# Row-maximum pass moved from one batch ahead to two batches ahead of the attention scores, with projection, stack refill and router scheduling shifted to match

A Trainium2 kernel in raw Bass, reviewed for correctness before it was run.

## The reference

~~~python
import numpy as np
import jax
import jax.numpy as jnp
def _softmax(x, axis=-1):
    return jax.nn.softmax(x, axis=axis)
def _gelu(x):
    return jax.nn.gelu(x, approximate=True)
def _silu(x):
    return jax.nn.silu(x)
def _sigmoid(x):
    return jax.nn.sigmoid(x)
def _layernorm(x, axis=-1, eps=1e-05):
    m = jnp.mean(x, axis=axis, keepdims=True)
    v = jnp.var(x, axis=axis, keepdims=True)
    return (x - m) / jnp.sqrt(v + eps)
def _scatter_add(tgt, idx, src, axis=0):
    return tgt.at[idx].add(src)
def _segment_sum(src, seg, n):
    return jax.ops.segment_sum(src, seg, n)
kernel_name = 'mk_recurrent_d1_jaxref_r8_281d79'
def setup_inputs(seed: int=0):
    np.random.seed(seed)
    _w = jnp.asarray
    def _L0_attn_setup():
        import math
        import jax, jax.numpy as jnp
        import numpy as np
        E = 128
        H = 16
        DH = E // H
        R = 8
        ALPHA = 16
        LORA_S = ALPHA / R
        def build_slopes(h):
            start = 2 ** (-2 ** (-(math.log2(h) - 3)))
            return jnp.asarray([start * start ** i for i in range(h)], dtype=jnp.float32)
        def _lora(x, W, A, Bm):
            return x @ W.T + x @ Bm.T @ A.T * LORA_S
        key = jax.random.key(seed)
        ks = jax.random.split(key, 12)
        B, T = (2, 256)
        x = jax.random.normal(ks[0], (B, T, E), dtype=jnp.float32)
        def lin(k):
            return jax.random.normal(k, (E, E), dtype=jnp.float32) / math.sqrt(E)
        inp = {'x': x, 'Wq': lin(ks[1]), 'Aq': jax.random.normal(ks[2], (E, R)) * 0.01, 'Bq': jax.random.normal(ks[3], (R, E)) * 0.01, 'Wk': lin(ks[4]), 'Ak': jax.random.normal(ks[5], (E, R)) * 0.01, 'Bk': jax.random.normal(ks[6], (R, E)) * 0.01, 'Wv': lin(ks[7]), 'Av': jax.random.normal(ks[8], (E, R)) * 0.01, 'Bv': jax.random.normal(ks[9], (R, E)) * 0.01, 'Wp': lin(ks[10])}
        return inp
    _L0_attn_in = _L0_attn_setup()
    def _L0_ffn_setup():
        import jax, jax.numpy as jnp
        import numpy as np
        E, D, H = (8, 128, 512)
        B, S = (4, 512)
        TEMPERATURE = 1.0
        key = jax.random.key(seed)
        ks = jax.random.split(key, 7)
        sc = 0.02
        return {'x': jax.random.normal(ks[0], (B, S, D), dtype=jnp.float32), 'W1': jax.random.normal(ks[1], (E, D, H), dtype=jnp.float32) * sc, 'b1': jax.random.normal(ks[2], (E, H), dtype=jnp.float32) * sc, 'W2': jax.random.normal(ks[3], (E, H, D), dtype=jnp.float32) * sc, 'b2': jax.random.normal(ks[4], (E, D), dtype=jnp.float32) * sc, 'Wr': jax.random.normal(ks[5], (D, E), dtype=jnp.float32) * sc, 'br': jax.random.normal(ks[6], (E,), dtype=jnp.float32) * sc}
    _L0_ffn_in = _L0_ffn_setup()
    _d = {'L0_attn_x': _L0_attn_in['x'], 'L0_attn_Wq': _L0_attn_in['Wq'], 'L0_attn_Aq': _L0_attn_in['Aq'], 'L0_attn_Bq': _L0_attn_in['Bq'], 'L0_attn_Wk': _L0_attn_in['Wk'], 'L0_attn_Ak': _L0_attn_in['Ak'], 'L0_attn_Bk': _L0_attn_in['Bk'], 'L0_attn_Wv': _L0_attn_in['Wv'], 'L0_attn_Av': _L0_attn_in['Av'], 'L0_attn_Bv': _L0_attn_in['Bv'], 'L0_attn_Wp': _L0_attn_in['Wp'], 'L0_ffn_W1': _L0_ffn_in['W1'], 'L0_ffn_b1': _L0_ffn_in['b1'], 'L0_ffn_W2': _L0_ffn_in['W2'], 'L0_ffn_b2': _L0_ffn_in['b2'], 'L0_ffn_Wr': _L0_ffn_in['Wr'], 'L0_ffn_br': _L0_ffn_in['br']}
    _x0 = _d['L0_attn_x']
    _d['L0_attn_x'] = jax.random.normal(jax.random.fold_in(jax.random.key(seed), 1), (16, 256, 128), dtype=_x0.dtype)
    del _x0
    return _d
def reference(L0_attn_x, L0_attn_Wq, L0_attn_Aq, L0_attn_Bq, L0_attn_Wk, L0_attn_Ak, L0_attn_Bk, L0_attn_Wv, L0_attn_Av, L0_attn_Bv, L0_attn_Wp, L0_ffn_W1, L0_ffn_b1, L0_ffn_W2, L0_ffn_b2, L0_ffn_Wr, L0_ffn_br):
    def _L0_attn_ref(x, Wq, Aq, Bq, Wk, Ak, Bk, Wv, Av, Bv, Wp):
        import math
        import jax, jax.numpy as jnp
        import numpy as np
        E = 128
        H = 16
        DH = E // H
        R = 8
        ALPHA = 16
        LORA_S = ALPHA / R
        def build_slopes(h):
            start = 2 ** (-2 ** (-(math.log2(h) - 3)))
            return jnp.asarray([start * start ** i for i in range(h)], dtype=jnp.float32)
        def _lora(x, W, A, Bm):
            return x @ W.T + x @ Bm.T @ A.T * LORA_S
        B, T, _ = x.shape
        slopes = build_slopes(H)
        q = _lora(x, Wq, Aq, Bq).reshape(B, T, H, DH).transpose(0, 2, 1, 3)
        k = _lora(x, Wk, Ak, Bk).reshape(B, T, H, DH).transpose(0, 2, 1, 3)
        v = _lora(x, Wv, Av, Bv).reshape(B, T, H, DH).transpose(0, 2, 1, 3)
        s = jnp.einsum('bhqd,bhkd->bhqk', q, k) / math.sqrt(DH)
        i = jnp.arange(T, dtype=jnp.float32)[:, None]
        j = jnp.arange(T, dtype=jnp.float32)[None, :]
        alibi = slopes[:, None, None] * (i - j)
        mask = jnp.triu(jnp.full((T, T), -jnp.inf, dtype=jnp.float32), 1)
        s = s + alibi[None] + mask
        p = jax.nn.softmax(s, axis=-1)
        o = jnp.einsum('bhqk,bhkd->bhqd', p, v).transpose(0, 2, 1, 3).reshape(B, T, E)
        return o @ Wp.T
    def _L0_ffn_ref(x, W1, b1, W2, b2, Wr, br):
        import jax, jax.numpy as jnp
        import numpy as np
        E, D, H = (8, 128, 512)
        B, S = (4, 512)
        TEMPERATURE = 1.0
        routing_logits = (x @ Wr + br) / TEMPERATURE
        routing_probs = jax.nn.softmax(routing_logits, axis=-1)
        indices = jnp.argmax(routing_probs, axis=-1)
        out = jnp.zeros_like(x)
        num_experts = W1.shape[0]
        for i in range(num_experts):
            mask = (indices == i).astype(x.dtype)[..., None]
            xi = x * mask
            h = jax.nn.relu(xi @ W1[i] + b1[i])
            out = out + (h @ W2[i] + b2[i])
        return out
    x = L0_attn_x
    xn = _layernorm(x, axis=-1)
    s = _L0_attn_ref(xn, L0_attn_Wq, L0_attn_Aq, L0_attn_Bq, L0_attn_Wk, L0_attn_Ak, L0_attn_Bk, L0_attn_Wv, L0_attn_Av, L0_attn_Bv, L0_attn_Wp)
    g = _silu(_L0_ffn_ref(xn, L0_ffn_W1, L0_ffn_b1, L0_ffn_W2, L0_ffn_b2, L0_ffn_Wr, L0_ffn_br))
    x = x + s * g
    return x
_drawn_inputs = setup_inputs
def setup_inputs(seed=0):
    import zlib
    import numpy as np
    out = dict(_drawn_inputs(seed))
    spreads = {}
    factors = {'L0_attn_Wq': 4.934,
     'L0_attn_Aq': 8.0,
     'L0_attn_Bq': 8.0,
     'L0_attn_Wk': 4.923,
     'L0_attn_Ak': 8.0,
     'L0_attn_Bk': 8.0,
     'L0_attn_Wv': 3.215,
     'L0_attn_Av': 8.0,
     'L0_attn_Bv': 8.0,
     'L0_attn_Wp': 3.233,
     'L0_ffn_W1': 5.006,
     'L0_ffn_b1': 8.0,
     'L0_ffn_W2': 4.081,
     'L0_ffn_b2': 5.131,
     'L0_ffn_Wr': 4.564,
     'L0_ffn_br': 8.0}
    for name, (base, spread) in spreads.items():
        noise = np.random.default_rng([zlib.crc32(name.encode()), seed]).standard_normal(out[name].shape)
        drawn = base * np.exp(spread * noise) if base else spread * noise
        out[name] = jnp.asarray(drawn.astype(out[name].dtype))
    for name, factor in factors.items():
        out[name] = (out[name] * factor).astype(out[name].dtype)
    return out
~~~

## The kernel before

This version passed the check below.

Parts that the change does not touch are left out, as marked.

~~~python
from contextlib import ExitStack
import numpy as np
import concourse.bass as bass
import concourse.mybir as mybir
F32 = mybir.dt.float32
BF16 = mybir.dt.bfloat16
I32 = mybir.dt.int32
U32 = mybir.dt.uint32
ALU = mybir.AluOpType
ACT = mybir.ActivationFunctionType
AX = mybir.AxisListType
P = 128
NB, T, D = 16, 256, 128
NT = NB * T // P
H, DH = 16, 8
NP = H // 2
BLK = 64
NBLK = T // BLK
RANK = 8
LORA_SCALE = 16 / RANK
E, HID = 8, 512
VL = BLK
NC_H = HID // P
W2, NB1, CROW = HID, HID + NC_H * D, HID + NC_H * D + NC_H
WB = CROW + D
SLOT_TILES = (NB * T + E * (P - 1)) // P
SLOT_ROWS = (SLOT_TILES + 3) // 4 * 4
EPS = 1e-5
LN_GROUPS = (slice(0, 4), slice(4, 16), slice(16, NT))
NEG = -1e30
PLACES_BOTH = ((2,), (5,), ())
PLACES_Q = ((0, 1), (3,), (4,))
PLACES_K = ((3, 4), (0,), (1,))
COPIES = [len(both) + len(q) + len(k) for both, q, k in zip(PLACES_BOTH, PLACES_Q, PLACES_K)]
PART_BUFS = 4
ROW_STEP = 8
CONST_SLOT, MAX_SLOT = 6, 7
FIRST_MAX, MAX_STEP = ROW_STEP + MAX_SLOT, 2 * ROW_STEP
MAX_PARTS = 4
HALF = 64
STACKS = 4
XT = ((0, 1), (1, 2)) + tuple((b, b + 2) for b in range(2, NB, 2))
NX = len(XT)
XT_OF = {b: m for m, (b0, b1) in enumerate(XT) for b in range(b0, b1)}
NORM_VEC, NORM_ACT = (0, 1), (2, 4, 5)
NORM_POOL = tuple(n for n in range(NT) if n not in NORM_VEC + NORM_ACT)
UNITS = ([(3, (p, p + 1)) for p in range(0, NP, 2)] + [(2, (p, p + 1)) for p in range(0, NP, 2)]
         + [(1, tuple(range(p, p + 4))) for p in (0, 4)] + [(0, tuple(range(NP)))])
NU = len(UNITS)
GROUPS = ((0, 1, 2), (3, 4, 5), (6, 7, 8), (9, 10), (), ())
NG = len(GROUPS)
LAST_MAX = 3
BURSTS = GROUPS[0:4]
NPV = len(BURSTS)
BURST_OF = {u: n for n, units in enumerate(BURSTS) for u in units}
BURST_AT = {1: 0, 2: 1, 3: 2, 4: 3}
PROBS = 8
AHEAD = 3
TURN_O, VALUES_OF, TURN_BACK, PROJECT, TURN_MAX, OUT, KEEP_O = 0, 4, 4, 4, 4, 5, 5
ROWS_TURN = 3 * NG + 2
TILE_OFFSETS = (2, 3, 5, 6)
TURNS = [ROWS_TURN + t // 4 * NG + TILE_OFFSETS[t % 4] for t in range(SLOT_TILES + 1)]
PLACES = [divmod(g, NG) for g in TURNS]
TILES_AT = {place: (t,) for t, place in enumerate(PLACES)}
QUADS = (SLOT_TILES + 3) // 4
ROWS_PLACE = divmod(ROWS_TURN, NG)
TURN_AT = {PLACES[4 * q - 2]: q for q in range(1, QUADS)} | {ROWS_PLACE: 0}
FETCH_AT = {divmod(ROWS_TURN - 3 + n, NG): (2 * n, 2 * n + 1) for n in range(4)}
FETCH_AT |= {divmod(TURNS[t - 8] + (1 if TURNS[t - 8] % NG == 0 else 0), NG): (t,) for t in range(8, SLOT_TILES)}
EXPERT_AT = {(0, g): g for g in range(NG)} | {(1, 1): 6, (1, 2): 7}
KEEP_ROWS_AT = {(0, 1): 0, (0, 2): 1, (0, 4): 2, (1, 2): 3}
K_ON_ACT = 2
CROW_AT = (2, 0)
CROW_SPREAD_AT = (2, 1)
FIRST_WEIGHTS_AT = (3, 2)
XT_AT = {(0, 3): (5,), (0, 4): (6, 7), (0, 5): (8,)}
LOGITS_AT = {divmod(i * NG + g + 1, NG): ms for (i, g), ms in XT_AT.items()}
CHOOSE_AT, COUNT_AT, RANK_AT, SEGMENTS_AT, SLOTS_AT = (1, 0), (1, 1), (1, 2), (1, 3), (1, 4)
TILE_HOT_AT = (1, 4)
ROW_HOT_AT = {(1, 5): (0, 1), (2, 0): (2,), (2, 1): (3,)}
IDS_AT, TILE_EXPERTS_AT = (2, 4), (2, 2)
BETWEEN_AT = (SEGMENTS_AT, TILE_EXPERTS_AT)
PROJECT_FIRST = {8: 2}
TURN_FIRST = {5: 2}
XT_LATE = (3, 4)
SQUARED = range(16, 24)
MOMENTS_LATE = range(24, NT)
CHUNK = 4
CHUNKS = NT // CHUNK
FIRST_LOAD = TURNS[-1] + 2
LOAD_AT = {divmod(FIRST_LOAD + c, NG): c for c in range(CHUNKS)}
GATE_AT = {divmod(FIRST_LOAD + 2 + c, NG): c for c in range(CHUNKS)}
PRODUCT_AT = {divmod(i * NG + g + 1, NG): c for (i, g), c in GATE_AT.items()}
GATED_AT = {max(divmod(i * NG + g + 1, NG), (2 * c + 3, 0)): c for (i, g), c in PRODUCT_AT.items() if c < CHUNKS - 1}
POOL_ADDS = 4
STORE_AT = {divmod(i * NG + g + 2, NG): c for (i, g), c in GATED_AT.items()}
def bank_uses():
    vec, act = [], []
    for b in range(2):
        act.append(("xT", b))
        vec.append(("qk", b))
    act.append(("v", 0))
    for u in range(NU):
        vec.append(("max", 0, u))
        if u in PROJECT_FIRST:
            vec.append(("qk", PROJECT_FIRST[u]))
        if u in TURN_FIRST:
            act.append(("xT", TURN_FIRST[u]))
    vec += [("logits", 0), ("logits", 1)]
    act.append(("nmax", 0))
    for m in XT_LATE:
        act.append(("xT", m))
        vec.append(("logits", m - 1))
    vec.append(("logits", XT_LATE[-1]))
    for i in range(NB):
        for g, units in enumerate(GROUPS):
            for u in units:
                act.append(("scores", i, u))
                if i + 1 < NB:
                    vec.append(("max", i + 1, u))
            if i > 0 and g == TURN_O:
                vec.append(("o_tok", i - 1))
            if i + 1 < NB and g == VALUES_OF:
                act.append(("v", i + 1))
            if i > 0 and g == TURN_BACK:
                act.append(("o2T", i - 1))
            if i + AHEAD < NB and g == PROJECT:
                vec.append(("qk", i + AHEAD))
            if i + 1 < NB and g == TURN_MAX:
                act.append(("nmax", i + 1))
            act += [("xT", m) for m in XT_AT.get((i, g), ())]
            vec += [("logits", m) for m in LOGITS_AT.get((i, g), ())]
            if i > 0 and g == OUT:
                act.append(("s", i - 1))
            if (i, g) == COUNT_AT:
                act.append(("counts",))
            if (i, g) == RANK_AT:
                vec.append(("rank",))
            if (i, g) == IDS_AT:
                vec.append(("ids",))
            if (i, g) == CROW_AT:
                vec.append(("crow",))
# ... lines 143 to 154 left out
VEC, ACTS = bank_uses()
def program(nc, x, w_dense, lora, br, b1, w_experts, const_f32, const_bf16, const_rows, zero_rows, out):
    x_tiles = x.rearrange("b (j p) d -> p (b j) d", p=P)
    out_tiles = out.rearrange("b (j p) d -> p (b j) d", p=P)
    xn_dram = nc.dram_tensor("normalised_rows", [NT * P, D], F32).ap()
    xn_tiles = xn_dram.rearrange("(n p) d -> p n d", p=P)
    y_dram = nc.dram_tensor("expert_rows", [(NT + SLOT_ROWS) * P, D], F32).ap()
# ... lines 162 to 164 left out
    with ctx:
        def sb(name, shape, dt=F32):
            return ctx.enter_context(nc.sbuf_tensor(name, shape, dt))
        def sem(name):
            return ctx.enter_context(nc.semaphore(name))
        banks = [ctx.enter_context(nc.psum_tensor(f"bank{i}", [P, 512], F32)) for i in range(8)]
# ... lines 171 to 266 left out
        S = {n: sem(n) for n in names}
# ... lines 268 to 286 left out
        def wait_act_emptied(eng, *key):
            k, use = ACTS[key]
            eng.wait_ge(act_empty[k], use + 1)
        def store_q(eng, b, part):
            eng.wait_ge(S[f"part{part + 1}_done"], b + 1)
            for c in PLACES_Q[part]:
                eng.dma_start(q_all[c::ROW_STEP, b % STACKS], parts[:, b % PART_BUFS, part, 0]).then_inc(S[f"q{part + 1}_out{b % PART_BUFS}"], 16)
        def store_k(eng, b, part):
            eng.wait_ge(S[f"part{part + 1}_done"], b + 1)
            for c in PLACES_K[part]:
                eng.dma_start(k_all[c::ROW_STEP, b % STACKS], parts[:, b % PART_BUFS, part, 1]).then_inc(S[f"q{part + 1}_out{b % PART_BUFS}"], 16)
        def load_const_rows(eng, c, s0, s1):
            for j in range(2):
# ... lines 300 to 303 left out
        def _(sp):
# ... lines 305 to 311 left out
            load_x(2, 8, 16)
            def clear_max_rows(b):
                wait_act_emptied(sp, "scores", b - STACKS, NU - 1)
                sp.dma_start(q_all[FIRST_MAX::MAX_STEP, b % STACKS], zero_rows.rearrange("x (p t) -> x p t", p=NP)).then_inc(S[f"max_zeroed{b % 2}"], 16)
            def store_both(b, part):
                sp.wait_ge(S[f"part{part + 1}_done"], b + 1)
                for c in PLACES_BOTH[part]:
                    sp.dma_start(qk_all[c::ROW_STEP, b % STACKS].rearrange("x p s t -> x p (s t)"),
                                 parts[:, b % PART_BUFS, part].rearrange("p s t -> p (s t)")).then_inc(S[f"q{part + 1}_out{b % PART_BUFS}"], 16)
            def load_max_rows(b):
                wait_act_emptied(sp, "nmax", b)
                sp.dma_start(q_all[FIRST_MAX::MAX_STEP, b % STACKS], nmaxT[b % 2][:, :]).then_inc(S[f"max_in{b % 2}"], 16)
            def keep_rows(c):
                if c == 0:
                    sp.wait_ge(S["xn_vec"], len(NORM_VEC))
                    sp.wait_ge(S["xn_act"], len(NORM_ACT))
                sp.wait_ge(S["xn_pool"], len([n for n in NORM_POOL if n < 8 * (c + 1)]))
                sp.dma_start(xn_tiles[:, 8 * c:8 * (c + 1), :], xn_all[:, 8 * c:8 * (c + 1), :]).then_inc(S["rows_kept"], 16)
            for b in range(AHEAD):
                for part in range(3):
                    store_both(b, part)
                    store_q(sp, b, part)
                    if b >= K_ON_ACT:
                        store_k(sp, b, part)
                if b == 0:
                    load_x(3, 16, 24)
                    load_x(4, 24, 32)
                    load_const_rows(sp, 1, 1, 2)
                if b == 1:
                    load_const_rows(sp, 2, 2, STACKS)
            load_max_rows(0)
            def load_expert(e):
                sp.dma_start(w_all[:, e, 0:NB1], w_experts[e]).then_inc(S["experts_in"], 16)
            def load_y(c):
                if c == 0:
                    for r in range(3):
                        sp.wait_ge(S[f"y_out{r}"], 16 * (SLOT_TILES // 3))
                tiles = slice(CHUNK * c, CHUNK * (c + 1))
                sp.dma_start(y_tok[:, tiles, :], y_tiles[:, tiles, :]).then_inc(S[f"gathered{c}"], 16)
            def store_out(c):
                if c < POOL_ADDS:
                    sp.wait_ge(S["added"], c + 1)
                else:
                    sp.wait_ge(S["added_vec"], c + 1 - POOL_ADDS)
                tiles = slice(CHUNK * c, CHUNK * (c + 1))
                sp.dma_start(out_tiles[:, tiles, :], y_tok[:, tiles, :]).then_inc(S["stored"], 16)
            for i in range(NB):
                for g in range(NG):
                    if i > 0 and g < 3 and i + 2 < NB:
                        if g == 0 and i + 2 >= STACKS:
                            clear_max_rows(i + 2)
                        store_both(i + 2, g)
                        store_q(sp, i + 2, g)
                        store_k(sp, i + 2, g)
                    if g == TURN_MAX + 1:
                        if i + 1 < NB:
                            load_max_rows(i + 1)
                    if (i, g) in EXPERT_AT:
                        load_expert(EXPERT_AT[i, g])
                    if (i, g) in KEEP_ROWS_AT:
                        keep_rows(KEEP_ROWS_AT[i, g])
                    if (i, g) in LOAD_AT:
                        load_y(LOAD_AT[i, g])
                    if (i, g) in STORE_AT:
                        store_out(STORE_AT[i, g])
            for c in range(CHUNKS - 1):
                if c not in STORE_AT.values() or [at for at, n in STORE_AT.items() if n == c][0] >= (NB, 0):
                    store_out(c)
# ... lines 380 to 385 left out
        def _(pool):
# ... lines 387 to 391 left out
            for r in range(2):
                pool.memset(nmax[r][:, :, :, :], 0.0).then_inc(S["nmax_zero"], 1)
            def third_part(b):
                r = b % PART_BUFS
                wait(pool, f"q3_out{r}", 16 * COPIES[2] * (b // PART_BUFS))
# ... lines 397 to 432 left out
            for n in (6, 7, 8, 9, 10, 11):
                normalise(n)
            pool.wait_ge(S["sums_done"], len(SQUARED))
            pool.tensor_scalar(sums[:, 1, :], sums[:, 0, :], -1.0 / D, None, ALU.mult).then_inc(S["means_done"], 1)
            for c in (1, 4):
                pool.tensor_scalar(stats[:, SQUARED.start:SQUARED.stop, c], sums[:, 0, :], 1.0 / D, None, ALU.mult).then_inc(S["means_kept"], 1)
            pool.memset(stats[:, SQUARED.start:SQUARED.stop, 5], 0.0).then_inc(S["means_kept"], 1)
            third_part(2)
            for n in range(12, 16):
                normalise(n)
            pool.wait_ge(S["nmr_done"], 3)
            for n in NORM_POOL:
                if n >= 16:
                    normalise(n)
            for i in range(NB):
                for g, units in enumerate(GROUPS):
                    if g == PROJECT + 1 and i + AHEAD < NB:
                        third_part(i + AHEAD)
                    if (i, g) == TILE_HOT_AT:
                        tile_numbers()
                    for t in FETCH_AT.get((i, g), ()):
                        if units:
                            wait_act_full(pool, "scores", i, units[-(t % 2) if t < 8 else 0])
                        fetch_rows(t)
                    for t in TILES_AT.get((i, g), ()):
# ... lines 458 to 462 left out
        def _(act):
# ... lines 464 to 480 left out
            def normalise(n):
                act.wait_ge(S["nmr_done"], 1 if n < 4 else 2)
                act.activation(xn_all[:, n, :], x_all[:, n, :], ACT.Identity, bias=nmr[:, n:n + 1], scale=rstd[:, n:n + 1]).then_inc(S["xn_act"], 1)
            def keep_xT(m):
                b0, b1 = XT[m]
                bank, emptied = wait_act_full(act, "xT", m)
                act.activation(xnT_all[:, b0:b1, :].rearrange("p b t -> p (b t)"), bank[:, 0:(b1 - b0) * T], ACT.Copy).then_inc(emptied, 1)
            def first_part(b):
                r = b % PART_BUFS
                bank, _ = wait_vec_full(act, "qk", b)
                wait(act, f"q1_out{r}", 16 * COPIES[0] * (b // PART_BUFS))
                act.activation(parts[:, r, 0], bank[:, :].rearrange("p (s t) -> p s t", s=2), ACT.Copy).then_inc(S["part1_done"], 1)
            def second_part(b):
                r = b % PART_BUFS
                wait_vec_emptied(act, "qk", b)
                wait(act, f"q2_out{r}", 16 * COPIES[1] * (b // PART_BUFS))
                act.activation(parts[:, r, 1], rem[:, b % 2], ACT.Copy).then_inc(S["part2_done"], 1)
            def keep_v(b):
# ... lines 499 to 505 left out
                last.then_inc(emptied, 1)
            def max_rows(b):
                r = b % 2
                wait(act, f"max_in{r}", 16 * (b // 2))
                bank, emptied = wait_act_full(act, "nmax", b)
                act.activation(nmaxT[r][:, :], bank[0:2 * MAX_PARTS * NP, 0:T], ACT.Copy).then_inc(emptied, 1)
            def counts():
# ... lines 513 to 536 left out
            for n in SQUARED:
                row_sum(n)
            first_part(2)
            second_part(2)
            for n in SQUARED[0:4]:
                row_square(n)
            max_rows(0)
            for n in SQUARED[4:]:
                row_square(n)
            for m in XT_LATE:
                keep_xT(m)
            deviation(2)
            act.activation(ln[:, 7, 0:1], ln[:, 4, 0:1], ACT.Exp, scale=-1.0)
            def out_o2T(b):
                bank, emptied = wait_act_full(act, "o2T", b)
                if b > 0:
                    wait_act_full(act, "s", b - 1)
                act.activation(o2T[:, :], bank[:, 0:2 * P], ACT.Copy).then_inc(emptied, 1)
            def out_s(b):
                bank, emptied = wait_act_full(act, "s", b)
                act.activation(s_all[:, 2 * b:2 * b + 2, :], bank[:, 0:2 * D].rearrange("p (j d) -> p j d", d=D), ACT.Copy, scale=0.5).then_inc(emptied, 1)
# ... lines 558 to 577 left out
            def keep_o(b):
                act.wait_ge(S["pv_ps"], (b + 1) * NPV)
                if b > 0:
                    wait_vec_full(act, "o_tok", b - 1)
                act.activation(oT[:, :], pv_bank[:, :], ACT.Copy).then_inc(S["oT_done"], 1)
            for i in range(NB):
                for g, units in enumerate(GROUPS):
                    for u in units:
# ... lines 586 to 588 left out
                            act.wait_ge(S["pv_ps"], (m - PROBS) // NU * NPV + BURST_OF[(m - PROBS) % NU] + 1)
                        bank, emptied = wait_act_full(act, "scores", i, u)
                        act.activation(probs[:, m % PROBS, 0:w], bank[:, 0:w], ACT.Exp).then_inc(emptied, 1)
                    if i + 1 < NB and g == VALUES_OF:
                        keep_v(i + 1)
                    if i > 0 and g == TURN_BACK:
                        out_o2T(i - 1)
                    if i + AHEAD < NB and g == PROJECT:
                        first_part(i + AHEAD)
                    if i + 1 < NB and g == TURN_MAX:
                        max_rows(i + 1)
                    if g == KEEP_O:
                        keep_o(i)
                    if i + AHEAD < NB and g == PROJECT + 1:
                        second_part(i + AHEAD)
                    if i > 0 and g == OUT:
                        out_s(i - 1)
                    if (i, g) == FIRST_WEIGHTS_AT:
                        act.wait_ge(S["tile_expert_done"], 1)
                        act.wait_ge(S["b1_done"], 1)
# ... lines 609 to 629 left out
        def _(dve):
            seq = [0]
            def then(ins):
                seq[0] += 1
                ins.then_inc(S["dve_seq"], 1)
                dve.wait_ge(S["dve_seq"], seq[0])
            def moments(c, n0, n1):
                dve.wait_ge(S[f"x_in{c}"], 16)
                for n in range(n0, n1):
                    last = dve.bn_stats(stats[:, n, :], x_all[:, n, :])
                return last
            def unit_max(b, u):
                n, pairs, ln_u = lens(u)
                bank, emptied = wait_vec_full(dve, "max", b, u)
                dve.tensor_reduce(row_max[b % 2][:, n, pairs[0]:pairs[-1] + 1],
                                  bank[:, 0:ln_u * len(pairs)].rearrange("p (c k) -> p c k", k=ln_u), AX.X, ALU.max).then_inc(emptied, 1)
            def between(group, k):
                if group == 1 and k in (1, 4, 7):
# ... lines 648 to 672 left out
            def normalise(n):
                dve.tensor_scalar(xn_all[:, n, :], x_all[:, n, :], rstd[:, n:n + 1], nmr[:, n:n + 1], ALU.mult, ALU.add).then_inc(S["xn_vec"], 1)
            def remainder(b):
                r = b % 2
                bank, emptied = wait_vec_full(dve, "qk", b)
                dve.wait_ge(S["part1_done"], b + 1)
                wait(dve, "part3_done", b - 1)
# ... lines 680 to 697 left out
            statistics(1)
            def max_parts(b, n):
                r = b % 2
                if n == 0:
                    for u in range(NU):
                        wait_vec_emptied(dve, "max", b, u)
                    if b >= 2:
                        wait_act_full(dve, "nmax", b - 2)
                    dve.wait_ge(S["nmax_zero"], 2)
                    dve.tensor_scalar(nmax[r][:, :, 0, :], row_max[r][:, :, :], -1.0, None, ALU.mult).then_inc(S["nmax1"], 1)
                if n == 1:
                    dve.wait_ge(S["nmax1"], b + 1)
                    dve.scalar_tensor_tensor(nmax_rem[:, :, :], row_max[r][:, :, :], -1.0, nmax[r][:, :, 0, :],
                                             ALU.mult, ALU.subtract).then_inc(S["nmax_r"], 1)
                if n == 2:
                    dve.wait_ge(S["nmax_r"], b + 1)
                    dve.tensor_copy(nmax[r][:, :, 1, :], nmax_rem[:, :, :]).then_inc(S["nmax2"], 1)
                if n == 3:
                    dve.wait_ge(S["nmax2"], b + 1)
                    dve.tensor_tensor(nmax[r][:, :, 2, :], nmax_rem[:, :, :], nmax[r][:, :, 1, :], ALU.subtract).then_inc(S["nmax3"], 1)
            shape = [P, NT, E]
            m3 = [rt[:, c, :].rearrange("p (n e) -> p n e", e=E) for c in range(3)]
            iota3 = iota8.unsqueeze(1).to_broadcast(shape)
            def keep_logits(m):
                b0, b1 = XT[m]
                tiles = slice(2 * b0, 2 * b1)
                bank, emptied = wait_vec_full(dve, "logits", m)
                if m == 0:
                    dve.wait_ge(S["br_in"], 16)
# ... lines 727 to 729 left out
            def choose():
                for m in range(NX):
                    wait_vec_emptied(dve, "logits", m)
                then(dve.tensor_reduce(r32[:, 0, :], logits[:, :, :], AX.X, ALU.max))
                then(dve.tensor_tensor(m3[0], logits[:, :, :], r32[:, 0, :].unsqueeze(2).to_broadcast(shape), ALU.is_equal))
                then(dve.tensor_tensor(m3[0], m3[0], iota3, ALU.mult))
                then(dve.tensor_reduce(r32[:, 1, :], m3[0], AX.X, ALU.min))
                dve.tensor_tensor(onehot_b[:, :, :], iota3, r32[:, 1, :].unsqueeze(2).to_broadcast(shape), ALU.is_equal).then_inc(S["onehot_done"], 1)
            def maxima_between(i, g, k):
                if k < 2:
                    unit_max(i + 1, GROUPS[g][len(GROUPS[g]) - 2 + k])
            def chained(ins, at, k):
                seq[0] += 1
                ins.then_inc(S["dve_seq"], 1)
                maxima_between(*at, k)
                dve.wait_ge(S["dve_seq"], seq[0])
            def segments():
                bank, _ = wait_vec_full(dve, "rank")
                dve.memset(r32[:, 2, :], 0.0)
                then(dve.tensor_scalar(r8i[:, 0, :], bank[:, NT * E:(NT + 1) * E], float(P - 1), None, ALU.add))
                chained(dve.tensor_scalar(r8i[:, 1, :], r8i[:, 0, :], P.bit_length() - 1, None, ALU.arith_shift_right), SEGMENTS_AT, 0)
                then(dve.tensor_copy(r8[:, 1, :], r8i[:, 1, :]))
# ... lines 752 to 766 left out
            def tile_onehot():
# ... lines 768 to 770 left out
                dve.tensor_scalar(tile_hot[:, :, 0, :], tile_hot[:, :, 1, :], place1, None, ALU.mult).then_inc(S["tile_place_done"], 1)
            def row_onehot(c):
                for n in range(8 * c, 8 * (c + 1)):
                    last = dve.tensor_scalar(row_hot[:, n, :], iota_row, r32[:, 5, n:n + 1], None, ALU.is_equal)
                last.then_inc(S["row_hot_done"], 1)
            def keep_ids():
# ... lines 777 to 779 left out
                wait_vec_emptied(dve, "ids")
                dve.tensor_scalar(from_row[:, :], r40[:, 1, :], -1.0, 0.0, ALU.add, ALU.max).then_inc(S["rows_done"], 1)
                then(dve.scalar_tensor_tensor(r40[:, 0, :], r40[:, 1, :], 0.0, spare_ids, ALU.is_equal, ALU.mult))
                dve.scalar_tensor_tensor(token_of[:, :], r40[:, 1, :], -1.0, r40[:, 0, :], ALU.add, ALU.add).then_inc(S["tokens_done"], 1)
# ... lines 784 to 790 left out
            def bias_columns():
                dve.wait_ge(S["b1_in"], 16)
                dve.tensor_scalar(w_all[:, :, NB1:CROW], b1_sb[:, :, :], -1.0, None, ALU.mult).then_inc(S["b1_done"], 1)
                then(dve.tensor_scalar(b1_cols, b1_sb[:, :, :].unsqueeze(3).to_broadcast([P, E, NC_H, E]), 0.0, None, ALU.max))
                flat = b1_flat[:, 0:E * NC_H * E]
                for c in range(NC_H):
                    dve.tensor_copy(flat[:, c * E::NC_H * E + 1][:, 0:E], b1_sb[:, :, c]).then_inc(S["b1_cols_done"], 1)
            for u in range(3, NU):
                unit_max(0, u)
                if u in PROJECT_FIRST:
                    remainder(PROJECT_FIRST[u])
            for n in range(4):
                max_parts(0, n)
                last = moments(4, MOMENTS_LATE[2 * n], MOMENTS_LATE[2 * n] + 2)
                if n == 3:
                    then(last)
            for m in range(XT_LATE[0]):
                keep_logits(m)
            dve.wait_ge(S["means_kept"], 3)
            dve.wait_ge(S["squares_done"], len(SQUARED))
            statistics(2)
            for m in XT_LATE:
                keep_logits(m)
            def divide(b, second):
                k, use = VEC["o_tok", b]
                ov = vec_bank[k][:, :].rearrange("p (c k) -> p c k", k=16)
                if not second:
                    dve.wait_ge(vec_full[k], use + 1)
                    dve.reciprocal(rz[:, :], ov[:, :, DH]).then_inc(S["rz_done"], 1)
                else:
                    dve.wait_ge(S["rz_done"], b + 1)
                    if b > 0:
# ... lines 823 to 825 left out
            def relu(t):
# ... lines 827 to 829 left out
                dve.tensor_tensor(hT[:, t % 2], vec_bank[k][:, :].rearrange("p (c k) -> p c k", c=NC_H),
                                  w_slot[t % 3][:, NB1:CROW].unsqueeze(2).to_broadcast([P, NC_H, P]), ALU.max).then_inc(vec_empty[k], 1)
            def keep_y(t):
                bank, emptied = wait_vec_full(dve, "y", t)
# ... lines 834 to 839 left out
            def gated(c, tiles):
                wait_act_emptied(dve, "s", (tiles.stop - 1) // 2)
                dve.wait_ge(S["gate_done"], c + 1)
                dve.tensor_tensor(y_tok[:, tiles, :], y_tok[:, tiles, :], s_all[:, tiles, :], ALU.mult).then_inc(S["gated_done"], 1)
            def add_x(c, tiles):
                dve.wait_ge(S["gated_done"], c + 1)
                dve.tensor_tensor(y_tok[:, tiles, :], y_tok[:, tiles, :], x_all[:, tiles, :], ALU.add).then_inc(S["added_vec"], 1)
            for i in range(NB):
                for g, units in enumerate(GROUPS):
                    if i + 1 < NB:
                        for u in units[:-2] if (i, g) in BETWEEN_AT else units:
                            unit_max(i + 1, u)
                    if g == TURN_O and i > 0:
                        divide(i - 1, False)
                        divide(i - 1, True)
                    for m in LOGITS_AT.get((i, g), ()):
                        keep_logits(m)
                    if (i, g) == CHOOSE_AT:
                        choose()
                    if (i, g) == SEGMENTS_AT:
                        segments()
                    if (i, g) == TILE_EXPERTS_AT:
                        tile_experts()
                    if g == LAST_MAX and i + 1 < NB:
                        for n in range(4):
                            max_parts(i + 1, n)
                    if (i, g) == SLOTS_AT:
                        token_slots()
                    if (i, g) == (0, 2):
                        bias_columns()
                    if (i, g) == TILE_HOT_AT:
                        tile_onehot()
                    if (i, g) in ROW_HOT_AT:
                        for c in ROW_HOT_AT[i, g]:
                            row_onehot(c)
                    if g == PROJECT and i + AHEAD < NB:
                        remainder(i + AHEAD)
                    if (i, g) == IDS_AT:
                        keep_ids()
                    for t in TILES_AT.get((i, g), ()):
                        if t < SLOT_TILES:
                            relu(t)
                        if t > 0:
                            keep_y(t - 1)
                    if (i, g) in PRODUCT_AT:
                        gate_product(PRODUCT_AT[i, g])
                    if (i, g) in GATED_AT:
                        c = GATED_AT[i, g]
                        gated(c, slice(CHUNK * c, CHUNK * (c + 1)))
# ... lines 889 to 900 left out
        def _(pe):
            def begin_vec(*key):
                k, use = VEC[key]
                if use > 0:
# ... lines 905 to 912 left out
            cold = zeros[:, :].bitcast(BF16)
            def warm(count, bank):
                for n in range(count):
                    pe.matmul(bank[:, :], cold[:, 0:P], cold.unsqueeze(1).to_broadcast([P, 2, 2 * D]), start=True, stop=True)
# ... lines 917 to 926 left out
            def turn(m):
# ... lines 928 to 932 left out
                last.then_inc(full, 1)
            def project(b):
                bank, full = begin_vec("qk", b)
                wait_act_emptied(pe, "xT", XT_OF[b])
# ... lines 937 to 970 left out
            def slot_tokens():
# ... lines 972 to 978 left out
                last.then_inc(full, 1)
            def stack_ready(b):
                if b < 3:
                    pe.wait_ge(S[f"const_rows{b}"], 16 * 2)
                for part in range(3):
                    pe.wait_ge(S[f"q{part + 1}_out{b % PART_BUFS}"], 16 * COPIES[part] * (b // PART_BUFS + 1))
                if b >= STACKS:
                    pe.wait_ge(S[f"max_zeroed{b % 2}"], 16 * ((b - STACKS) // 2 + 1))
            def max_pair(b, u, c, bank):
                n, pairs, ln_u = lens(u)
                q, k, p = q_stack[b % STACKS], k_stack[b % STACKS], pairs[c]
# ... lines 990 to 1009 left out
            def scores_mask(u, bank, full):
# ... lines 1011 to 1016 left out
                last.then_inc(full, 1)
            def max_scores(b, u):
                if u == 0:
                    stack_ready(b)
                bank, full = begin_vec("max", b, u)
                for c in range(len(UNITS[u][1])):
                    max_pair(b, u, c, bank)
                max_mask(u, bank, full)
            def scores(b, u):
                if u == 0:
                    stack_ready(b)
                    pe.wait_ge(S[f"max_in{b % 2}"], 16 * (b // 2 + 1))
                    if b + 1 < NB:
                        stack_ready(b + 1)
                bank, full = begin_act("scores", b, u)
                if b + 1 < NB:
                    max_bank, max_full = begin_vec("max", b + 1, u)
                for c in range(len(UNITS[u][1])):
                    scores_pair(b, u, c, bank)
                    if b + 1 < NB:
                        max_pair(b + 1, u, c, max_bank)
                scores_mask(u, bank, full)
                if b + 1 < NB:
                    max_mask(u, max_bank, max_full)
            def values(b, burst):
                if burst == 0:
                    pe.wait_ge(S["v_half_done"], b + 1)
                    wait_act_emptied(pe, "v", b)
                    wait(pe, "oT_done", b)
                for w in BURSTS[burst]:
                    n, pairs, ln_u = lens(w)
                    kb = NBLK - 1 - n
# ... lines 1049 to 1054 left out
                last.then_inc(S["pv_ps"], 1)
            def turn_max(b):
                pe.wait_ge(S["nmax3"], b + 1)
                bank, full = begin_act("nmax", b)
# ... lines 1059 to 1129 left out
            project_v(0)
            warm(12, pv_bank)
            pe.wait_ge(S["masks_in"], 16)
            for u in range(NU):
                max_scores(0, u)
                if u in PROJECT_FIRST:
                    project(PROJECT_FIRST[u])
                if u in TURN_FIRST:
                    turn(TURN_FIRST[u])
                warm(1, pv_bank)
            route(0)
            route(1)
            turn_max(0)
            for m in XT_LATE:
                turn(m)
                route(m - 1)
            route(XT_LATE[-1])
            for i in range(NB):
                for g, units in enumerate(GROUPS):
                    for u in units:
                        scores(i, u)
                    if g in BURST_AT:
                        values(i, BURST_AT[g])
                    if i > 0 and g == TURN_O:
                        turn_o(i - 1)
                    if i + 1 < NB and g == VALUES_OF:
                        project_v(i + 1)
                    if i > 0 and g == TURN_BACK:
                        turn_o_back(i - 1)
                    if i + AHEAD < NB and g == PROJECT:
                        project(i + AHEAD)
                    if i + 1 < NB and g == TURN_MAX:
                        turn_max(i + 1)
                    for m in XT_AT.get((i, g), ()):
                        turn(m)
                    for m in LOGITS_AT.get((i, g), ()):
                        route(m)
                    if i > 0 and g == OUT:
                        out_project(i - 1)
                    if (i, g) == COUNT_AT:
                        count_tiles()
                    if (i, g) == RANK_AT:
# ... lines 1172 to 1227 left out
def kernel(L0_attn_x, L0_attn_Wq, L0_attn_Aq, L0_attn_Bq, L0_attn_Wk, L0_attn_Ak, L0_attn_Bk, L0_attn_Wv, L0_attn_Av,
# ... lines 1229 to 1252 left out
    args = [nc.dram_tensor(n, a.shape, mybir.dt.from_np(a.dtype), kind="ExternalInput").ap() for n, a in arrays.items()]
    out = nc.dram_tensor("out", (NB, T, D), F32, kind="ExternalOutput").ap()
# ... lines 1255 to 1258 left out
~~~

## The change

The change runs the row maxima of a batch two iterations before its scores instead of one, so that splitting, transposing and loading the maxima leaves the critical path between batches. Projections go four batches ahead and stack refills three ahead. Batch 4, where the distance changes, gets its maxima in separate slots (`LONE_MAX`) at the end of iterations 2 and 3. Prologue work, expert loads, one-hot building and the constant-row step are moved to fill the gaps.

~~~diff
--- before.py
+++ after.py
@@ -54,10 +54,17 @@
 NPV = len(BURSTS)
 BURST_OF = {u: n for n, units in enumerate(BURSTS) for u in units}
 BURST_AT = {1: 0, 2: 1, 3: 2, 4: 3}
 PROBS = 8
-AHEAD = 3
-TURN_O, VALUES_OF, TURN_BACK, PROJECT, TURN_MAX, OUT, KEEP_O = 0, 4, 4, 4, 4, 5, 5
+AHEAD = 4
+TURN_O, VALUES_OF, TURN_BACK, PROJECT, OUT, KEEP_O = 0, 4, 4, 4, 5, 5
+CLOSE = 3
+LONE_MAX = {(CLOSE - 1, 5): (0, 1, 2, 3), (CLOSE, 4): (4, 5, 6, 7), (CLOSE, 5): (8, 9, 10)}
+PARTS_AT = {(i, LAST_MAX): i + 1 for i in range(CLOSE)} | {(CLOSE, 5): CLOSE + 1} | {(i, 0): i + 1 for i in range(CLOSE + 1, NB - 1)}
+TURN_MAX_AT = {(i, 4): i + 1 for i in range(CLOSE)} | {(CLOSE, 5): CLOSE + 1} | {(i, 2): i + 1 for i in range(CLOSE + 1, NB - 1)}
+LOAD_MAX_AT = {(i, 5): i + 1 for i in range(CLOSE + 1)} | {(i, 3): i + 1 for i in range(CLOSE + 1, NB - 1)}
+def partner(i):
+    return i + 1 if i < CLOSE else i + 2
 ROWS_TURN = 3 * NG + 2
 TILE_OFFSETS = (2, 3, 5, 6)
 TURNS = [ROWS_TURN + t // 4 * NG + TILE_OFFSETS[t % 4] for t in range(SLOT_TILES + 1)]
 PLACES = [divmod(g, NG) for g in TURNS]
@@ -66,20 +73,20 @@
 ROWS_PLACE = divmod(ROWS_TURN, NG)
 TURN_AT = {PLACES[4 * q - 2]: q for q in range(1, QUADS)} | {ROWS_PLACE: 0}
 FETCH_AT = {divmod(ROWS_TURN - 3 + n, NG): (2 * n, 2 * n + 1) for n in range(4)}
 FETCH_AT |= {divmod(TURNS[t - 8] + (1 if TURNS[t - 8] % NG == 0 else 0), NG): (t,) for t in range(8, SLOT_TILES)}
-EXPERT_AT = {(0, g): g for g in range(NG)} | {(1, 1): 6, (1, 2): 7}
+EXPERT_AT = {(0, 0): (0, 1), (0, 1): (2,), (0, 2): (3,), (0, 3): (4,), (0, 4): (5,), (1, 1): (6,), (1, 2): (7,)}
 KEEP_ROWS_AT = {(0, 1): 0, (0, 2): 1, (0, 4): 2, (1, 2): 3}
 K_ON_ACT = 2
-CROW_AT = (2, 0)
-CROW_SPREAD_AT = (2, 1)
+CROW_AT = (2, 4)
+CROW_SPREAD_AT = (2, 5)
 FIRST_WEIGHTS_AT = (3, 2)
 XT_AT = {(0, 3): (5,), (0, 4): (6, 7), (0, 5): (8,)}
 LOGITS_AT = {divmod(i * NG + g + 1, NG): ms for (i, g), ms in XT_AT.items()}
 CHOOSE_AT, COUNT_AT, RANK_AT, SEGMENTS_AT, SLOTS_AT = (1, 0), (1, 1), (1, 2), (1, 3), (1, 4)
 TILE_HOT_AT = (1, 4)
-ROW_HOT_AT = {(1, 5): (0, 1), (2, 0): (2,), (2, 1): (3,)}
-IDS_AT, TILE_EXPERTS_AT = (2, 4), (2, 2)
+ROW_HOT_AT = {(1, 5): 0, (2, 0): 1, (2, 1): 2, (2, 2): 3}
+IDS_AT, TILE_EXPERTS_AT = (2, 4), (2, 3)
 BETWEEN_AT = (SEGMENTS_AT, TILE_EXPERTS_AT)
 PROJECT_FIRST = {8: 2}
 TURN_FIRST = {5: 2}
 XT_LATE = (3, 4)
@@ -105,30 +112,31 @@
         if u in PROJECT_FIRST:
             vec.append(("qk", PROJECT_FIRST[u]))
         if u in TURN_FIRST:
             act.append(("xT", TURN_FIRST[u]))
-    vec += [("logits", 0), ("logits", 1)]
     act.append(("nmax", 0))
+    vec += [("logits", 0), ("logits", 1), ("qk", 3)]
     for m in XT_LATE:
         act.append(("xT", m))
         vec.append(("logits", m - 1))
     vec.append(("logits", XT_LATE[-1]))
     for i in range(NB):
         for g, units in enumerate(GROUPS):
             for u in units:
                 act.append(("scores", i, u))
-                if i + 1 < NB:
-                    vec.append(("max", i + 1, u))
+                if partner(i) < NB:
+                    vec.append(("max", partner(i), u))
             if i > 0 and g == TURN_O:
                 vec.append(("o_tok", i - 1))
             if i + 1 < NB and g == VALUES_OF:
                 act.append(("v", i + 1))
             if i > 0 and g == TURN_BACK:
                 act.append(("o2T", i - 1))
             if i + AHEAD < NB and g == PROJECT:
                 vec.append(("qk", i + AHEAD))
-            if i + 1 < NB and g == TURN_MAX:
-                act.append(("nmax", i + 1))
+            vec += [("max", CLOSE + 1, u) for u in LONE_MAX.get((i, g), ())]
+            if (i, g) in TURN_MAX_AT:
+                act.append(("nmax", TURN_MAX_AT[i, g]))
             act += [("xT", m) for m in XT_AT.get((i, g), ())]
             vec += [("logits", m) for m in LOGITS_AT.get((i, g), ())]
             if i > 0 and g == OUT:
                 act.append(("s", i - 1))
@@ -338,9 +346,10 @@
                     load_x(4, 24, 32)
                     load_const_rows(sp, 1, 1, 2)
                 if b == 1:
                     load_const_rows(sp, 2, 2, STACKS)
-            load_max_rows(0)
+                if b == 2:
+                    load_max_rows(0)
             def load_expert(e):
                 sp.dma_start(w_all[:, e, 0:NB1], w_experts[e]).then_inc(S["experts_in"], 16)
             def load_y(c):
                 if c == 0:
@@ -356,19 +365,19 @@
                 tiles = slice(CHUNK * c, CHUNK * (c + 1))
                 sp.dma_start(out_tiles[:, tiles, :], y_tok[:, tiles, :]).then_inc(S["stored"], 16)
             for i in range(NB):
                 for g in range(NG):
-                    if i > 0 and g < 3 and i + 2 < NB:
-                        if g == 0 and i + 2 >= STACKS:
-                            clear_max_rows(i + 2)
-                        store_both(i + 2, g)
-                        store_q(sp, i + 2, g)
-                        store_k(sp, i + 2, g)
-                    if g == TURN_MAX + 1:
-                        if i + 1 < NB:
-                            load_max_rows(i + 1)
+                    if i > 0 and g < 3 and i + 3 < NB:
+                        if g == 0 and i + 3 >= STACKS:
+                            clear_max_rows(i + 3)
+                        store_both(i + 3, g)
+                        store_q(sp, i + 3, g)
+                        store_k(sp, i + 3, g)
+                    if (i, g) in LOAD_MAX_AT:
+                        load_max_rows(LOAD_MAX_AT[i, g])
                     if (i, g) in EXPERT_AT:
-                        load_expert(EXPERT_AT[i, g])
+                        for e in EXPERT_AT[i, g]:
+                            load_expert(e)
                     if (i, g) in KEEP_ROWS_AT:
                         keep_rows(KEEP_ROWS_AT[i, g])
                     if (i, g) in LOAD_AT:
                         load_y(LOAD_AT[i, g])
@@ -439,8 +448,9 @@
             pool.memset(stats[:, SQUARED.start:SQUARED.stop, 5], 0.0).then_inc(S["means_kept"], 1)
             third_part(2)
             for n in range(12, 16):
                 normalise(n)
+            third_part(3)
             pool.wait_ge(S["nmr_done"], 3)
             for n in NORM_POOL:
                 if n >= 16:
                     normalise(n)
@@ -542,10 +552,12 @@
                 row_square(n)
             max_rows(0)
             for n in SQUARED[4:]:
                 row_square(n)
+            first_part(3)
             for m in XT_LATE:
                 keep_xT(m)
+            second_part(3)
             deviation(2)
             act.activation(ln[:, 7, 0:1], ln[:, 4, 0:1], ACT.Exp, scale=-1.0)
             def out_o2T(b):
                 bank, emptied = wait_act_full(act, "o2T", b)
@@ -594,10 +606,10 @@
                     if i > 0 and g == TURN_BACK:
                         out_o2T(i - 1)
                     if i + AHEAD < NB and g == PROJECT:
                         first_part(i + AHEAD)
-                    if i + 1 < NB and g == TURN_MAX:
-                        max_rows(i + 1)
+                    if (i, g) in TURN_MAX_AT:
+                        max_rows(TURN_MAX_AT[i, g])
                     if g == KEEP_O:
                         keep_o(i)
                     if i + AHEAD < NB and g == PROJECT + 1:
                         second_part(i + AHEAD)
@@ -736,9 +748,9 @@
                 then(dve.tensor_reduce(r32[:, 1, :], m3[0], AX.X, ALU.min))
                 dve.tensor_tensor(onehot_b[:, :, :], iota3, r32[:, 1, :].unsqueeze(2).to_broadcast(shape), ALU.is_equal).then_inc(S["onehot_done"], 1)
             def maxima_between(i, g, k):
                 if k < 2:
-                    unit_max(i + 1, GROUPS[g][len(GROUPS[g]) - 2 + k])
+                    unit_max(partner(i), GROUPS[g][len(GROUPS[g]) - 2 + k])
             def chained(ins, at, k):
                 seq[0] += 1
                 ins.then_inc(S["dve_seq"], 1)
                 maxima_between(*at, k)
@@ -800,15 +812,16 @@
                 if u in PROJECT_FIRST:
                     remainder(PROJECT_FIRST[u])
             for n in range(4):
                 max_parts(0, n)
-                last = moments(4, MOMENTS_LATE[2 * n], MOMENTS_LATE[2 * n] + 2)
-                if n == 3:
-                    then(last)
-            for m in range(XT_LATE[0]):
-                keep_logits(m)
+            last = moments(4, MOMENTS_LATE.start, MOMENTS_LATE.stop)
+            keep_logits(0)
+            keep_logits(1)
+            remainder(3)
+            keep_logits(2)
             dve.wait_ge(S["means_kept"], 3)
             dve.wait_ge(S["squares_done"], len(SQUARED))
+            then(last)
             statistics(2)
             for m in XT_LATE:
                 keep_logits(m)
             def divide(b, second):
@@ -845,11 +858,11 @@
                 dve.wait_ge(S["gated_done"], c + 1)
                 dve.tensor_tensor(y_tok[:, tiles, :], y_tok[:, tiles, :], x_all[:, tiles, :], ALU.add).then_inc(S["added_vec"], 1)
             for i in range(NB):
                 for g, units in enumerate(GROUPS):
-                    if i + 1 < NB:
+                    if partner(i) < NB:
                         for u in units[:-2] if (i, g) in BETWEEN_AT else units:
-                            unit_max(i + 1, u)
+                            unit_max(partner(i), u)
                     if g == TURN_O and i > 0:
                         divide(i - 1, False)
                         divide(i - 1, True)
                     for m in LOGITS_AT.get((i, g), ()):
@@ -859,24 +872,29 @@
                     if (i, g) == SEGMENTS_AT:
                         segments()
                     if (i, g) == TILE_EXPERTS_AT:
                         tile_experts()
-                    if g == LAST_MAX and i + 1 < NB:
+                    if (i, g) == (CLOSE, 5):
+                        for u in LONE_MAX[i, g]:
+                            unit_max(CLOSE + 1, u)
+                    if (i, g) in PARTS_AT:
                         for n in range(4):
-                            max_parts(i + 1, n)
+                            max_parts(PARTS_AT[i, g], n)
                     if (i, g) == SLOTS_AT:
                         token_slots()
                     if (i, g) == (0, 2):
                         bias_columns()
                     if (i, g) == TILE_HOT_AT:
                         tile_onehot()
                     if (i, g) in ROW_HOT_AT:
-                        for c in ROW_HOT_AT[i, g]:
-                            row_onehot(c)
+                        row_onehot(ROW_HOT_AT[i, g])
                     if g == PROJECT and i + AHEAD < NB:
                         remainder(i + AHEAD)
                     if (i, g) == IDS_AT:
                         keep_ids()
+                    if (i, g) in ((CLOSE - 1, 5), (CLOSE, 4)):
+                        for u in LONE_MAX[i, g]:
+                            unit_max(CLOSE + 1, u)
                     for t in TILES_AT.get((i, g), ()):
                         if t < SLOT_TILES:
                             relu(t)
                         if t > 0:
@@ -1025,19 +1043,19 @@
             def scores(b, u):
                 if u == 0:
                     stack_ready(b)
                     pe.wait_ge(S[f"max_in{b % 2}"], 16 * (b // 2 + 1))
-                    if b + 1 < NB:
-                        stack_ready(b + 1)
+                    if partner(b) < NB:
+                        stack_ready(partner(b))
                 bank, full = begin_act("scores", b, u)
-                if b + 1 < NB:
-                    max_bank, max_full = begin_vec("max", b + 1, u)
+                if partner(b) < NB:
+                    max_bank, max_full = begin_vec("max", partner(b), u)
                 for c in range(len(UNITS[u][1])):
                     scores_pair(b, u, c, bank)
-                    if b + 1 < NB:
-                        max_pair(b + 1, u, c, max_bank)
+                    if partner(b) < NB:
+                        max_pair(partner(b), u, c, max_bank)
                 scores_mask(u, bank, full)
-                if b + 1 < NB:
+                if partner(b) < NB:
                     max_mask(u, max_bank, max_full)
             def values(b, burst):
                 if burst == 0:
                     pe.wait_ge(S["v_half_done"], b + 1)
@@ -1136,15 +1154,17 @@
                     project(PROJECT_FIRST[u])
                 if u in TURN_FIRST:
                     turn(TURN_FIRST[u])
                 warm(1, pv_bank)
+            turn_max(0)
             route(0)
             route(1)
-            turn_max(0)
+            project(3)
             for m in XT_LATE:
                 turn(m)
                 route(m - 1)
             route(XT_LATE[-1])
+            warm(6, pv_bank)
             for i in range(NB):
                 for g, units in enumerate(GROUPS):
                     for u in units:
                         scores(i, u)
@@ -1157,10 +1177,12 @@
                     if i > 0 and g == TURN_BACK:
                         turn_o_back(i - 1)
                     if i + AHEAD < NB and g == PROJECT:
                         project(i + AHEAD)
-                    if i + 1 < NB and g == TURN_MAX:
-                        turn_max(i + 1)
+                    for u in LONE_MAX.get((i, g), ()):
+                        max_scores(CLOSE + 1, u)
+                    if (i, g) in TURN_MAX_AT:
+                        turn_max(TURN_MAX_AT[i, g])
                     for m in XT_AT.get((i, g), ()):
                         turn(m)
                     for m in LOGITS_AT.get((i, g), ()):
                         route(m)
~~~

## The check

The check is the build for the chip, then a run in the instruction-level simulator with its race detector on. The run must end, and the outputs must be finite and agree with the reference within bounds. The ways it can end:

A. it passes
B. a data race: two accesses to the same memory (SBUF, PSUM or DRAM) that nothing orders, a PSUM bank conflict among them
C. a semaphore race: a wait that different increments can meet, or an increment or clear that is not ordered with a wait and can change what the wait sees
D. deadlock or hang: instructions wait on each other for ever, whether the build finds the cycle, the simulator stops, or the run times out
E. NaN or inf turns up in an output or on the way
F. wrong values: finite, but they differ from the reference by more than the check allows
G. a read of memory that was never written or still holds another tile's data, or an access out of bounds
H. the build refuses the kernel: no space, an operand or instruction that the hardware rules do not allow, or a check of the builder such as low-precision accumulation
I. the chip stops the program with an error

## The review, before the run

**Stack buffers.** Iteration i now uses stacks i (scores), i+1 (waiting), i+2 (maxima) and i+3 (being filled), which are four distinct slots modulo `STACKS = 4`. The refill of i+3 overwrites batch i-1. `clear_max_rows(i + 3)` first waits for `scores(i-1, NU-1)` to be emptied, and the later stores follow it in SP order. Safe.

**`parts` and `rem`.** `first_part(i+4)` waits for `q1_out` of batch i in the same slot, and `remainder(b)` waits for `part3_done >= b-1`. Batch 3 enters the prologue on PE, ACT, DVE, Pool and SP alike. Its `third_part(3)` follows the Pool normalisations that `turn(3)` and `turn(4)` need, so no cycle forms.

**Coverage of maxima.** `partner` gives 1, 2, 3, 5, 6, …, 15. `LONE_MAX` gives units 0–3, 4–7 and 8–10 of batch 4, which is all eleven. `PARTS_AT`, `TURN_MAX_AT` and `LOAD_MAX_AT` each name 1..15 once.

**Bank order.** The `vec` and `act` lists match PE order: qk, lone maxima, nmax, xT, logits, s. DVE takes `remainder(7)` before the lone maxima at (3,4), and the lone maxima before `max_parts(4)` at (3,5). The hidden `crow` drain must come before the four lone maxima at (2,5), or its bank could block PE. This is a small deadlock risk.

**`row_max`, `nmax`, `nmax_rem`, `nmaxT`.** Parity two still holds. `max_parts(4)` reads `row_max[0]` at (3,5), and `unit_max(6)` overwrites it from (4,0). `nmax_rem` reuse is ordered through PE, which waits `nmax3` in `turn_max`. `nmaxT` reuse waits on `max_in`.

**Deferred `then(last)`.** The increment goes on the last `bn_stats` before `statistics(2)`. It is sound if `keep_logits` and `remainder` do not use `dve_seq`; none of their visible waits does.

**`max_in`.** `load_max_rows(b+2)` needs `turn_max(b+2)`, which PE issues after its wait at `scores(b,0)`. Ordered.

**`max_zeroed`, the least trusted place.** Even batches share `max_zeroed0`. `clear(4)` is issued at SP (1,0) and brings it to 16. `clear(6)` is issued at SP (3,0) and brings it to 32. PE first waits for batch 4 (`>= 16`) in `stack_ready(4)`, called by `max_scores(4, 0)` at (2,5).

Before `clear(6)`, SP waits for `scores(2,10)` emptied, from PE group (2,3). It also waits for `nmax 3` emptied in `load_max_rows(3)` at (2,5), from `turn_max(3)` at PE (2,4). Both PE events precede `stack_ready(4)`, and after `turn_max(3)` PE still has the token-id and `crow` matmuls of (2,4) to run. No other engine waits on this semaphore in the code shown.

Nothing therefore makes PE pass `stack_ready(4)` before `clear(6)` may increment. The wait for 16 can be met by increments of either DMA. The Trainium skill's DMA page says that completions on one issuing engine are not FIFO, and that two DMAs in flight on one semaphore can satisfy a wait early.

In the old code, `clear(6)` at (4,0) followed `load_max_rows(4)` at (3,5), which implied that PE had passed `stack_ready(4)` at (3,0). That link is gone for batch 4.

From batch 5 on, `stack_ready(b)` runs at `scores(b-2,0)`, and `clear(b+2)` waits for `scores(b-2,10)`, so the order holds. Only the transition batch is exposed. In time, `clear(4)` lands long before, so values would probably be right; the race detector is what should object.

**Numerics.** The arithmetic is unchanged.

Chances: A 0.30, B 0.05, C 0.53, D 0.07, E 0.01, F 0.02, G 0.01, H 0.01, I 0.00.

Forecast: C

## The result

The version failed with a semaphore race.

~~~text
SemaphoreRace: PE (I-5097) waits for semaphore $144 max_zeroed0 >= 16, which can be met by SP (I-145) (incremented it to 16) and also by SP (I-195) (incremented it to 32): on hardware the wait may pass after either.
~~~

## The repair

A later version passed the same check. Against the failing version:

~~~diff
--- before.py
+++ after.py
@@ -1028,30 +1028,32 @@
             def scores_mask(u, bank, full):
                 n, pairs, ln_u = lens(u)
                 for a in range(2):
                     rows = slice(HALF * a, HALF * (a + 1))
                     last = pe.matmul(bank[rows, 0:ln_u * len(pairs)].rearrange("p (c k) -> p c k", k=ln_u)[:, :, 0:BLK], ident_b[rows, rows],
                                      mask_kq[rows].unsqueeze(1).to_broadcast([HALF, len(pairs), BLK]), start=False, stop=True,
                                      skip_group_check=True)
                 last.then_inc(full, 1)
             def max_scores(b, u):
-                if u == 0:
+                if (b, u) == (0, 0):
                     stack_ready(b)
                 bank, full = begin_vec("max", b, u)
                 for c in range(len(UNITS[u][1])):
                     max_pair(b, u, c, bank)
                 max_mask(u, bank, full)
             def scores(b, u):
                 if u == 0:
                     stack_ready(b)
                     pe.wait_ge(S[f"max_in{b % 2}"], 16 * (b // 2 + 1))
                     if partner(b) < NB:
                         stack_ready(partner(b))
+                    if b == CLOSE - 1:
+                        stack_ready(CLOSE + 1)
                 bank, full = begin_act("scores", b, u)
                 if partner(b) < NB:
                     max_bank, max_full = begin_vec("max", partner(b), u)
                 for c in range(len(UNITS[u][1])):
                     scores_pair(b, u, c, bank)
                     if partner(b) < NB:
                         max_pair(partner(b), u, c, max_bank)
                 scores_mask(u, bank, full)
                 if partner(b) < NB:
~~~

## Which parts matter

Each of these was run through the same check:

- only the part of the repair at lines 1037 to 1037 (from `if u == 0:`) of the failing version: failed with a semaphore race, as before
- only the part of the repair at lines 1049 to 1049 (from `bank, full = begin_act("scores", b, u)`) of the failing version: passed the check

## Why

The semaphore is `max_zeroed0`. Its only incrementer in the code shown is `clear_max_rows(b)` for even `b`, issued by SP when `i + 3 >= STACKS` at `g == 0`. The first is the clear for batch 4 at SP place (1,0), which brings it to 16. The second is the clear for batch 6 at (3,0), which brings it to 32. These match the two SP increments in the message.

PE waits in `stack_ready(b)` for `16 * ((b - STACKS) // 2 + 1)`. On the even semaphore that is 16 only for batch 4. `partner(i)` yields 1, 2, 3, 5, 6, … and never 4. Batch 4 is therefore waited for in two places only: `max_scores(CLOSE + 1, 0)`, called from `LONE_MAX` at PE place (2,5), and later `scores(4, 0)`.

The wait for 16 is unambiguous if PE passes it before SP can issue the clear for batch 6. Before that clear, SP has waited for these late PE events:
- `load_max_rows(3)` at (2,5) needs the result of `turn_max(3)`, which PE issues at (2,4).
- `clear_max_rows(6)` itself has `wait_act_emptied(sp, "scores", b - STACKS, NU - 1)`, that is unit 10 of batch 2, which PE issues at (2,3).

Both come before PE reaches (2,5). In the code shown, SP does not wait on `max_zeroed0` for the clear of batch 4 before it issues the clear for batch 6. So the second increment may be issued, and land, before PE evaluates its first wait for 16.

The old schedule did not have this hole. PE called `stack_ready(4)` at `scores(3, 0)`. The clear for batch 6 came at SP (4,0), after `load_max_rows(4)` at (3,5), which needs `turn_max(4)` from PE (3,4). From batch 5 on, the new schedule is also ordered. `stack_ready(b)` runs at `scores(b - 2, 0)`, and the clear for `b + 2` waits for the last unit of `scores(b - 2)`. Only the batch at the change of distance lost its early wait.

The repair that counts is in `scores`: `if b == CLOSE - 1:` followed by `stack_ready(CLOSE + 1)`. PE now passes the wait for 16 before it issues any unit of `scores(2)`. Those units lead to the ACT drain of unit 10, that drain lets SP past its wait, and only then is the clear for batch 6 issued. This is a true chain from the wait to the second increment, so it cures the race and does not merely quiet the checker. That part alone passed.

The other edit, `if (b, u) == (0, 0):` in `max_scores`, does not cure anything. Alone it failed as before: it drops the wait at (2,5) and leaves `scores(4, 0)` as the first wait for 16, which is later still. Beside the effective part it removes a repeated call of `stack_ready(4)`. The passing run of the effective part keeps that repeat at (2,5) and the one at `scores(4, 0)`, so the check accepted these repeats after an ordered wait.

The evidence does not settle which of the two calls is I-5097, nor whether the output would have matched the reference.

## On a chip

The Trainium skill's DMA page says a DMA's engines finish independently, and that two DMAs in flight on one semaphore can fill the count before the earlier one has landed. The code issues the two clears two iterations apart; no run shown measures when the first lands.

## The review in hindsight

The review named the fault, the semaphore, the batch and the letter. The deciding step was to list the PE events that SP had waited for before the second increment ("`scores(2,10)` emptied" and "`nmax 3` emptied") and to place them against `stack_ready(4)` at PE (2,5). Comparing with the old chain through `load_max_rows(4)` at (3,5) then showed which link the change had removed. Checking batch 5 onward confined the fault to the transition batch.

One gap: it discusses only the wait in `max_scores(4, 0)` and does not mention that `scores(4, 0)` makes the same wait for 16. The partial run that removed the first and still failed shows that this second wait is exposed too once the first is gone.

## What to carry to other kernels

When a change alters how far ahead a stage runs, check each counting semaphore at the batch where the distance changes, not only in the steady state. For each engine's first wait for a value, find the next increment of that semaphore and look for a chain of waits from the waiter to that increment's issue. If there is none, one repair to try is to move the wait ahead of something the incrementing engine already waits for, as the passing part did, after checking that the increment it needs does not depend on work the moved wait now holds back. An increment issued long before the wait does not close the question, because the later increment can also satisfy it.
